# A change to a kernel

A Trainium2 kernel in raw Bass. Each change is traced through the code before it is run; then its result is given, and at the end why.

## The inputs

The reference program's inputs, by name, type and shape:

~~~text
r_dense: float32 [512, 128]
ids: int32 [512, 26]
tbl_0: float32 [12500, 128]
tbl_1: float32 [125000, 128]
tbl_2: float32 [1250, 128]
tbl_3: float32 [12500, 128]
tbl_4: float32 [1000, 128]
tbl_5: float32 [1000, 128]
tbl_6: float32 [1000, 128]
tbl_7: float32 [12500, 128]
tbl_8: float32 [12500, 128]
tbl_9: float32 [1250, 128]
tbl_10: float32 [12500, 128]
tbl_11: float32 [1250, 128]
tbl_12: float32 [1000, 128]
tbl_13: float32 [1250, 128]
tbl_14: float32 [1250, 128]
tbl_15: float32 [1250, 128]
tbl_16: float32 [1000, 128]
tbl_17: float32 [12500, 128]
tbl_18: float32 [1250, 128]
tbl_19: float32 [12500, 128]
tbl_20: float32 [12500, 128]
tbl_21: float32 [1250, 128]
tbl_22: float32 [1250, 128]
tbl_23: float32 [1000, 128]
tbl_24: float32 [1250, 128]
tbl_25: float32 [1250, 128]
W_top1: float32 [479, 512]
b_top1: float32 [512]
W_top2: float32 [512, 256]
b_top2: float32 [256]
W_top3: float32 [256, 1]
~~~

## The kernel

This version passes the check below.

~~~python
from contextlib import ExitStack
import concourse.bass as bass
from concourse import mybir
P = 128
BATCH = 512
TILES = BATCH // P
D = 128
SIZES = [12500, 125000, 1250, 12500, 1000, 1000, 1000, 12500, 12500, 1250, 12500, 1250, 1000, 1250, 1250, 1250, 1000,
         12500, 1250, 12500, 12500, 1250, 1250, 1000, 1250, 1250]
FIELDS = len(SIZES)
PLACES = FIELDS + 1
PAD = 32
SAMPLES = 4
H1 = 512
H2 = 256
ONEHOT = [4, 5, 6, 12, 16, 23, 2, 9, 11, 13, 14, 15]
K_OH = len(ONEHOT)
OH_ROWS = P
OH_CHUNKS = [-(-SIZES[f] // OH_ROWS) for f in ONEHOT]
KINDS = sorted(set(OH_CHUNKS))
MOST = max(OH_CHUNKS)
TABLES = 2
IDS = 3
HEADED = 2
HEAD = 3
PARTS = 3
HOTS = 8
GROUP = 4
CHUNKS_PER_ROW = 3
CHUNKS_BEHIND = 14
GRAMS_FIRST = {40: 1, 42: 2, 44: 3, 53: 5, 54: 6}
TILE_ROWS_FIRST = {43: (2, 0), 46: (2, 1), 50: (2, 2), 51: (2, 3)}
LAYER1_FIRST = {48: 1, 49: 2}
LAYER2_FIRST = {52: 1}
ACT_EVERY = 5
DENSE_AFTER = 5
COPIED_AFTER = 8
ROWS_AFTER = {3: [(0, 0), (0, 1)], 5: [(0, 2), (0, 3)], 7: [(1, 0)], 8: [(1, 1)], 10: [(1, 2)], 11: [(1, 3)]}
GATHERED = [f for f in range(FIELDS) if f not in ONEHOT]
PLACE_FIELDS = ONEHOT + GATHERED
FIRST = 1 + K_OH
ROW_TILES = TILES
LOOKUP_BANKS = 6
GROUPS = [(a, min(4, PLACES - a)) for a in range(FIRST, PLACES, 4)]
CHUNKS = 3
QUADS = P // PAD
LOW = FIELDS - QUADS * CHUNKS
SMALL = LOW - QUADS * CHUNKS
HIGH_ROWS = [LOW + CHUNKS * (g + 1) for g in range(QUADS)]
LOW_ROWS = [LOW - CHUNKS * g for g in range(QUADS)]
LOW_AT = [PAD - n for n in LOW_ROWS]
SMALL_AT = [PAD * (QUADS - SMALL + n) + HIGH_ROWS[QUADS - SMALL + n] for n in range(SMALL)]
MOVES = QUADS + SMALL
SHARED_MOVES = 3
PIECES = H2 // P
BLOCKS = H1 // P
BIAS_AT = PAD + HIGH_ROWS[1]
HALVES = 2
COUPLE = 2
COUPLED = PAD + FIELDS
GRAM_BANKS = 4
BANK = 512
QH = P // SAMPLES // HALVES
ACT_SAMPLES = 2
WARM_UP = 24
LOW_PARTS = {(i, OH_CHUNKS[i] // 2 + 1): (i + 1, 0, OH_CHUNKS[i + 1]) for i in range(1, K_OH - 1)}
LOW_PARTS.update({(0, 0): (0, 0, HEAD), (0, 4): (0, HEAD, OH_CHUNKS[0]), (0, 5): (1, 0, HEAD),
                  (1, 1): (1, HEAD, OH_CHUNKS[1])})
def timeline():
    steps = []
    for i in range(K_OH):
        steps.append(("onehot", 0, i))
        steps += [("rows", t, g) for t, g in ROWS_AFTER.get(i, [])]
    steps += [("gram", 0, 0), ("gram", 0, 1), ("rows", 2, 0), ("gram", 1, 0), ("gram", 1, 1), ("rows", 2, 1),
              ("dense", 0, 0), ("layer1", 0, 0), ("layer1", 0, 1), ("rows", 2, 2), ("layer2", 0, 0), ("rows", 2, 3),
              ("gram", 2, 0), ("gram", 2, 1), ("dense", 1, 0), ("layer1", 1, 0), ("layer1", 1, 1),
              ("rows", 3, 0), ("rows", 3, 1), ("layer2", 1, 0), ("rows", 3, 2), ("dense", 2, 0), ("layer1", 2, 0),
              ("layer1", 2, 1), ("rows", 3, 3), ("gram", 3, 0), ("gram", 3, 1), ("layer2", 2, 0), ("dense", 3, 0),
              ("layer1", 3, 0), ("layer2", 3, 0), ("layer3", 3, 0)]
    return steps
STEPS = timeline()
def banks_filled(step):
    return sum(kind == "rows" for kind, _, _ in STEPS[:STEPS.index(step) + 1])
def first_hot(i):
    return sum(OH_CHUNKS[:i])
def ends_group(k):
    return k % GROUP == GROUP - 1 or k + 1 in [first_hot(i + 1) for i in range(K_OH)]
def groups_used(n):
    return sum(ends_group(k) for k in range(n - 1)) + 1
def chunks_first(j):
    return min(j * CHUNKS_PER_ROW - CHUNKS_BEHIND, first_hot(K_OH))
def split_parts(i, c):
    return i + min(i, HEADED) + (1 if i >= HEADED or c < HEAD else 2)
def by_both(t, u):
    return t == TILES - 1 and u % 2 == 1
def units_ready(t, u):
    if by_both(t, u):
        return u // 2 + 1
    return t + 1 + (u // 2 if t == TILES - 1 else 0)
def by_scalar(k):
    return k % ACT_EVERY == ACT_EVERY - 1
def hots_made(k, scalar):
    return sum(by_scalar(x) == scalar for x in range(k + 1))
def dlrm_tower(nc, dense, ids, ids_oh, tbls, small, w1, w2, tail, ends, out):
    f32, f32r, i32 = mybir.dt.float32, mybir.dt.float32r, mybir.dt.int32
    ALU, ACT = mybir.AluOpType, mybir.ActivationFunctionType
    with ExitStack() as ctx:
        def sb(name, shape, dt=f32):
            return ctx.enter_context(nc.sbuf_tensor(name, shape, dt))
        def pb(name, shape):
            return ctx.enter_context(nc.psum_tensor(name, shape, f32))
        def sem(name):
            return ctx.enter_context(nc.semaphore(name))
        idx = sb("idx", [P, TILES, len(GATHERED)], i32)
        dense_t = sb("dense_t", [D, BATCH])
        rows = sb("rows", [P, ROW_TILES, len(GATHERED), D])
        XT = sb("XT", [P, BATCH, PAD])
        Zt = sb("Zt", [P, TILES, CHUNKS, P])
        Zlow = sb("Zlow", [LOW, 2, LOW, P])
        w1_sb = sb("w1_sb", [P, CHUNKS + 1, H1])
        w2_sb = sb("w2_sb", [P, BLOCKS, H2])
        tail_sb = sb("tail_sb", [P, 2, PIECES])
        ident = sb("ident", [P, P])
        h1 = sb("h1", [P, BLOCKS, P])
        h2 = sb("h2", [P, PIECES, P])
        ends_sb = sb("ends_sb", [P, 2, H2])
        h2_sum_sb = sb("h2_sum_sb", [P, H2])
        h2_part = sb("h2_part", [P, H2])
        y_column = sb("y_column", [P, TILES - 1])
        y = sb("y", [1, P])
        ids_bc = sb("ids_bc", [OH_ROWS, IDS, BATCH], i32)
        rownum_i = sb("rownum_i", [OH_ROWS, len(KINDS), MOST], i32)
        rownum = sb("rownum", [OH_ROWS, len(KINDS), MOST])
        minus_row = sb("minus_row", [OH_ROWS, len(KINDS), MOST])
        table = sb("table", [OH_ROWS, TABLES, MOST * D])
        t_hi = sb("t_hi", [OH_ROWS, PARTS, MOST * D], f32r)
        t_lo = sb("t_lo", [OH_ROWS, PARTS, MOST * D], f32r)
        hot = sb("hot", [OH_ROWS, HOTS, BATCH], f32r)
        apart = sb("apart", [OH_ROWS, 2, BATCH])
        tp = pb("tp", [P, 2, BATCH])
        work = pb("work", [P, LOOKUP_BANKS, BANK])
        gr = work[:, 0:GRAM_BANKS, :].rearrange("p (h k) (q n) -> p h (k q) n", h=HALVES, n=COUPLE * PAD)
        l2 = work[:, GRAM_BANKS, :]
        l1 = work[:, GRAM_BANKS + 1, :].rearrange("p (u b) -> p u b", b=P)
        idx_in, dense_in, w1_in, w2_in = sem("idx_in"), sem("dense_in"), sem("w1_in"), sem("w2_in")
        ids_in = [sem(f"ids_in{i}") for i in range(K_OH)]
        tail_in = [sem(f"tail_in{i}") for i in range(HEADED)]
        table_in = [sem(f"table_in{i}") for i in range(K_OH)]
        rows_in = [[sem(f"rows_in{t}_{g}") for g in range(len(GROUPS))] for t in range(TILES)]
        low_in = [sem(f"low_in{t}") for t in range(TILES)]
        tail_in_last, ends_in = sem("tail_in_last"), sem("ends_in")
        low_in_pool, y_out = sem("low_in_pool"), sem("y_out")
        ident_zero, ident_ready, xt_ready, zt_ready = (
            sem("ident_zero"), sem("ident_ready"), sem("xt_ready"), sem("zt_ready"))
        iota_ready, rownum_ready = sem("iota_ready"), sem("rownum_ready")
        hi_ready, lo_ready, apart_ready = sem("hi_ready"), sem("lo_ready"), sem("apart_ready")
        hot_dve, hot_act, hot_used = sem("hot_dve"), sem("hot_act"), sem("hot_used")
        lookup_copied, last_copied, dense_copied = sem("lookup_copied"), sem("last_copied"), sem("dense_copied")
        tp_full, tp_empty = sem("tp_full"), sem("tp_empty")
        gram_full, gram_dve, gram_act = sem("gram_full"), sem("gram_dve"), sem("gram_act")
        low_dve, low_act = sem("low_dve"), sem("low_act")
        l1_part, l1_full, h1_ready, l2_full = sem("l1_part"), sem("l1_full"), sem("h1_ready"), sem("l2_full")
        h1_act, h2_act = sem("h1_act"), sem("h2_act")
        h2_sum, h2_ready, l3_full, y_ready = sem("h2_sum"), sem("h2_ready"), sem("l3_full"), sem("y_ready")
        def lookup_bank(i):
            return work[:, i % LOOKUP_BANKS, :]
        def l1_block(t, u):
            if t < TILES - 1:
                return l1[:, u, :]
            if u < COUPLE:
                return tp[:, u, 0:P]
            return work[:, u - COUPLE, 0:P]
        def l2_block(t, v):
            if t < TILES - 1:
                return l2[:, 0:H2]
            return l1[:, 0, :] if v == 0 else work[:, GRAM_BANKS // HALVES, 0:P]
        l3 = l2[0:1, H2:H2 + P]
        block = ctx.enter_context(nc.Block())
        def low_stars(queue, t, quadrants, moved):
            queue.wait_ge(low_dve, HALVES * (t + 1))
            queue.wait_ge(low_act, HALVES * (t + 1))
            queue.wait_ge(zt_ready, 1)
            for g in quadrants:
                n = LOW_ROWS[g]
                queue.dma_start(Zt[PAD * g + LOW_AT[g]:PAD * (g + 1), t, :, :].rearrange("n c b -> n (c b)"),
                                Zlow[0:n, t % 2, n - CHUNKS:n, :].rearrange("n c b -> n (c b)")).then_inc(moved, 16)
        @block.sync
        def _(sp):
            def table_ids(i):
                if i >= IDS:
                    sp.wait_ge(hot_used, groups_used(first_hot(i - IDS + 1)))
                sp.dma_start(ids_bc[:, i % IDS, :],
                             ids_oh[i:i + 1, :].broadcast_to((OH_ROWS, BATCH))).then_inc(ids_in[i], 16)
            sp.dma_start(idx[:], ids.rearrange("p (t f) -> p t f", t=TILES)).then_inc(idx_in, 16)
            table_ids(0)
            for i in range(K_OH):
                n = OH_CHUNKS[i]
                if i >= TABLES:
                    sp.wait_ge(lo_ready, split_parts(i - TABLES, MOST))
                for part, (c0, c1) in enumerate([(0, HEAD), (HEAD, n)] if i < HEADED else [(0, n)]):
                    if i == 0 and part == 0:
                        continue
                    sp.dma_start(table[:, i % TABLES, c0 * D:c1 * D],
                                 small[i][:, c0 * D:c1 * D]).then_inc(table_in[i] if part == 0 else tail_in[i], 16)
                if i > 0:
                    table_ids(i)
                if i == DENSE_AFTER:
                    sp.dma_start(dense_t[:], dense).then_inc(dense_in, 16)
            sp.dma_start(w1_sb[:], w1).then_inc(w1_in, 16)
            sp.dma_start(w2_sb[:], w2.rearrange("(j p) k -> p j k", p=P)).then_inc(w2_in, 16)
            sp.dma_start(tail_sb[:], tail).then_inc(tail_in_last, 16)
            sp.dma_start(ends_sb[:], ends.broadcast_to((P, 2 * H2)).rearrange("p (e k) -> p e k", e=2)).then_inc(ends_in, 16)
            def result(t):
                sp.wait_ge(y_ready, t + 1)
                if t < TILES - 1:
                    sp.dma_start(out[t * P:(t + 1) * P, :], y_column[:, t:t + 1]).then_inc(y_out, 16)
                else:
                    sp.dma_start(out[t * P:(t + 1) * P, :].rearrange("p o -> o p"), y[:]).then_inc(y_out, 16)
            for t in range(TILES):
                low_stars(sp, t, range(QUADS - (SHARED_MOVES if t == TILES - 1 else 0)), low_in[t])
                for n, at in enumerate(SMALL_AT):
                    sp.dma_start(Zt[at:at + 1, t, n:SMALL, :],
                                 Zlow[n:n + 1, t % 2, n:SMALL, :]).then_inc(low_in[t], 16)
                if t:
                    result(t - 1)
            result(TILES - 1)
            sp.wait_ge(y_out, 16 * TILES)
        @block.gpsimd
        def _(pool):
            nc.gpsimd.memset(ident[:], 0.0).then_inc(ident_zero, 1)
            for v, n in enumerate(KINDS):
                nc.gpsimd.iota(rownum_i[:, v, :], pattern=[[1, MOST]], base=0,
                               channel_multiplier=n).then_inc(iota_ready, 1)
            pool.wait_ge(ident_zero, 1)
            nc.gpsimd.affine_select(out=ident[:], in_=ident[:], compare_op=ALU.not_equal, fill=1.0, base=0,
                                    pattern=[[-1, P]], channel_multiplier=1).then_inc(ident_ready, 1)
            def row_turn(j):
                if 0 < chunks_first(j) and chunks_first(j - 1) < first_hot(K_OH):
                    pool.wait_ge(hot_used, groups_used(chunks_first(j)))
                if j in GRAMS_FIRST:
                    pool.wait_ge(gram_full, GRAMS_FIRST[j])
                if j in TILE_ROWS_FIRST:
                    pool.wait_ge(tp_full, banks_filled(("rows", *TILE_ROWS_FIRST[j])))
                if j in LAYER1_FIRST:
                    pool.wait_ge(l1_part, LAYER1_FIRST[j])
                if j in LAYER2_FIRST:
                    pool.wait_ge(l2_full, LAYER2_FIRST[j])
            pool.wait_ge(idx_in, 16)
            for t in range(TILES):
                for g, (a, n) in enumerate(GROUPS):
                    for place in range(a, a + n):
                        f = PLACE_FIELDS[place - 1]
                        row_turn(t * len(GATHERED) + place - FIRST)
                        nc.gpsimd.indirect_dma_start(
                            rows[:, t, place - FIRST, :], None, tbls[f],
                            bass.IndirectOffsetOnAxis(ap=idx[:, t, place - FIRST:place - FIRST + 1], axis=0)).then_inc(rows_in[t][g], 16)
            low_stars(nc.gpsimd, TILES - 1, range(QUADS - SHARED_MOVES, QUADS), low_in_pool)
        @block.tensor
        def _(pe):
            banks, halves = 0, 0
            def from_dense(t, u):
                nc.tensor.matmul(l1_block(t, u), w1_sb[:, CHUNKS, u * P:(u + 1) * P], dense_t[:, t * P:(t + 1) * P],
                                 start=t == TILES - 1 or u == 0, stop=False)
            def from_pairs(t, u):
                for c in range(CHUNKS):
                    last = nc.tensor.matmul(l1_block(t, u), w1_sb[:, c, u * P:(u + 1) * P],
                                            Zt[:, t, c, :], start=False,
                                            stop=c == CHUNKS - 1 and (t == TILES - 1 or u == BLOCKS - 1))
                return last
            pe.wait_ge(ident_ready, 1)
            for _ in range(WARM_UP):
                nc.tensor.transpose(l1[:, 0, :], ident[:], ident[:])
            for kind, t, i in STEPS:
                tile = slice(t * P, (t + 1) * P)
                bank = banks % 2
                if kind == "rows":
                    if banks >= 2:
                        pe.wait_ge(tp_empty, banks - 1)
                    banks += 1
                if kind == "rows":
                    a, n = GROUPS[i]
                    pe.wait_ge(rows_in[t][i], 16 * n)
                    for j in range(n):
                        last = nc.tensor.transpose(tp[:, bank, j * P:(j + 1) * P],
                                                   rows[:, t, a + j - FIRST, :], ident[:])
                    last.then_inc(tp_full, 1)
                elif kind == "onehot":
                    n = OH_CHUNKS[i]
                    if i >= LOOKUP_BANKS:
                        pe.wait_ge(lookup_copied, i - LOOKUP_BANKS + 1)
                    bank = lookup_bank(i)
                    for c in range(n):
                        k = first_hot(i) + c
                        if c == 0 or (i < HEADED and c == HEAD):
                            pe.wait_ge(hi_ready, split_parts(i, c))
                            pe.wait_ge(lo_ready, split_parts(i, c))
                        pe.wait_ge(hot_act if by_scalar(k) else hot_dve, hots_made(k, by_scalar(k)))
                        nc.tensor.matmul(bank, t_hi[:, i % PARTS, c * D:(c + 1) * D], hot[:, k % HOTS, :],
                                         start=c == 0, stop=False)
                        last = nc.tensor.matmul(bank, t_lo[:, i % PARTS, c * D:(c + 1) * D],
                                                hot[:, k % HOTS, :], start=False, stop=c == n - 1)
                        if ends_group(k):
                            last.then_inc(hot_used, 1)
                elif kind == "gram":
                    pe.wait_ge(tp_empty, banks_filled(("rows", t, len(GROUPS) - 1)))
                    if halves == 0:
                        pe.wait_ge(lookup_copied, K_OH - 1)
                        pe.wait_ge(last_copied, 1)
                        pe.wait_ge(dense_copied, 1)
                        pe.wait_ge(xt_ready, 1)
                    if t == 1 and i == 0:
                        pe.wait_ge(lookup_copied, K_OH)
                    if halves >= HALVES:
                        pe.wait_ge(gram_dve, halves - HALVES + 1)
                        pe.wait_ge(gram_act, halves - HALVES + 1)
                    for q in range(QH):
                        for s in range(0, SAMPLES, COUPLE):
                            b = t * P + (i * SAMPLES + s) * QH + COUPLE * q
                            last = nc.tensor.matmul(gr[PAD * s:PAD * s + COUPLED, halves % HALVES, q, 0:COUPLE * FIELDS],
                                                    XT[:, b:b + COUPLE, :].rearrange("d s n -> d (s n)")[:, 0:COUPLED],
                                                    XT[:, b:b + COUPLE, 1:PLACES], start=True, stop=True)
                    last.then_inc(gram_full, 1)
                    halves += 1
                elif kind == "dense":
                    if t == 0:
                        pe.wait_ge(w1_in, 16)
                        pe.wait_ge(dense_in, 16)
                    elif t < TILES - 1:
                        pe.wait_ge(h1_ready, t)
                    else:
                        pe.wait_ge(gram_dve, HALVES * TILES - 1)
                        pe.wait_ge(gram_act, HALVES * TILES - 1)
                        pe.wait_ge(tp_empty, banks)
                    for u in range(BLOCKS):
                        from_dense(t, u)
                elif kind == "layer1" and t == TILES - 1:
                    pe.wait_ge(gram_dve, HALVES * TILES)
                    pe.wait_ge(gram_act, HALVES * TILES)
                    pe.wait_ge(low_in[t], 16 * (MOVES - SHARED_MOVES))
                    pe.wait_ge(low_in_pool, 16 * SHARED_MOVES)
                    for u in range(BLOCKS):
                        from_pairs(t, u).then_inc(l1_full, 1)
                elif kind == "layer1":
                    if i == 0:
                        pe.wait_ge(gram_dve, HALVES * (t + 1))
                        pe.wait_ge(gram_act, HALVES * (t + 1))
                        pe.wait_ge(low_in[t], 16 * MOVES)
                    for u in range(i * BLOCKS // 2, (i + 1) * BLOCKS // 2):
                        last = from_pairs(t, u)
                    last.then_inc(l1_part, 1)
                elif kind == "layer2" and t < TILES - 1:
                    if t == 0:
                        pe.wait_ge(w2_in, 16)
                    else:
                        pe.wait_ge(y_ready, t)
                    pe.wait_ge(h1_ready, t + 1)
                    for u in range(BLOCKS):
                        last = nc.tensor.matmul(l2_block(t, 0), h1[:, u, :], w2_sb[:, u, :], start=u == 0,
                                                stop=u == BLOCKS - 1)
                    last.then_inc(l2_full, 1)
                elif kind == "layer2":
                    for v in range(PIECES):
                        for u in range(BLOCKS):
                            if by_both(t, u):
                                pe.wait_ge(h1_act, units_ready(t, u))
                            else:
                                pe.wait_ge(h1_ready, units_ready(t, u))
                            last = nc.tensor.matmul(l2_block(t, v), w2_sb[:, u, v * P:(v + 1) * P],
                                                    h1[:, u, :], start=u == 0, stop=u == BLOCKS - 1)
                        last.then_inc(l2_full, 1)
                elif kind == "layer3":
                    for v in range(PIECES):
                        if v == 0:
                            pe.wait_ge(h2_ready, 1)
                        else:
                            pe.wait_ge(h2_act, 1)
                        last = nc.tensor.matmul(l3, tail_sb[:, 1, v:v + 1], h2[:, v, :], start=v == 0,
                                                stop=v == PIECES - 1)
                    last.then_inc(l3_full, 1)
        def column(s):
            return s % COUPLE * FIELDS
        def copy_low(copy, t, h, half, s):
            first = h * SAMPLES * QH + s // COUPLE * COUPLE * QH + s % COUPLE
            end = first + COUPLE * QH - 1
            return copy(Zlow[:, t % 2, :, first:end:COUPLE],
                        gr[PAD * s:PAD * s + LOW, half, :, column(s):column(s) + LOW].rearrange("n q m -> n m q"))
        def copy_high(copy, t, h, half, s):
            first = h * SAMPLES * QH + s // COUPLE * COUPLE * QH + s % COUPLE
            end = first + COUPLE * QH - 1
            for g, n in enumerate(HIGH_ROWS):
                last = copy(Zt[PAD * g:PAD * g + n, t, :, first:end:COUPLE],
                            gr[PAD * s:PAD * s + n, half, :, column(s) + n - CHUNKS:column(s) + n].rearrange("n q c -> n c q"))
            return last
        @block.scalar
        def _(act):
            banks, halves = 0, 0
            def high_part(i, c0, c1):
                act.wait_ge(tail_in[i] if i < HEADED and c0 else table_in[i], 16)
                if i >= PARTS:
                    act.wait_ge(hot_used, groups_used(first_hot(i - PARTS + 1)))
                nc.scalar.copy(t_hi[:, i % PARTS, c0 * D:c1 * D],
                               table[:, i % TABLES, c0 * D:c1 * D]).then_inc(hi_ready, 1)
            mine = [k for k in range(first_hot(K_OH)) if by_scalar(k)]
            table_of = [i for i in range(K_OH) for _ in range(OH_CHUNKS[i])]
            def mine_in(i):
                return [k for k in mine if table_of[k] == i]
            def distance(j):
                i = table_of[mine[j]]
                act.wait_ge(ids_in[i], 16)
                act.wait_ge(rownum_ready, 2)
                if j >= 2:
                    act.wait_ge(hot_act, j - 1)
                c = mine[j] - first_hot(i)
                nc.scalar.activation(apart[:, j % 2, :], ids_bc[:, i % IDS, :], ACT.Abs,
                                     bias=minus_row[:, KINDS.index(OH_CHUNKS[i]), c:c + 1]).then_inc(apart_ready, 1)
            def one_hot(k):
                j = mine.index(k)
                act.wait_ge(apart_ready, j + 1)
                if k >= HOTS:
                    act.wait_ge(hot_used, groups_used(k - HOTS + 1))
                nc.scalar.activation(hot[:, k % HOTS, :], apart[:, j % 2, :], ACT.Relu, bias=1.0,
                                     scale=-1.0).then_inc(hot_act, 1)
                if 0 < j < len(mine) - 1:
                    distance(j + 1)
            def copy_lookups(i):
                act.wait_ge(hot_used, groups_used(first_hot(i + 1)))
                if i == K_OH - 1:
                    nc.scalar.copy(XT[:, 0:P, 1 + i], lookup_bank(i)[:, 0:P]).then_inc(last_copied, 1)
                    nc.scalar.copy(XT[:, P:BATCH, 1 + i], lookup_bank(i)[:, P:BATCH]).then_inc(lookup_copied, 1)
                else:
                    nc.scalar.copy(XT[:, :, 1 + i], lookup_bank(i)).then_inc(lookup_copied, 1)
            nc.scalar.dma_start(table[:, 0, 0:HEAD * D], small[0][:, 0:HEAD * D]).then_inc(table_in[0], 16)
            high_part(0, 0, HEAD)
            distance(0)
            high_part(0, HEAD, OH_CHUNKS[0])
            one_hot(mine_in(0)[0])
            high_part(1, 0, HEAD)
            distance(1)
            high_part(1, HEAD, OH_CHUNKS[1])
            for kind, t, i in STEPS:
                if kind == "onehot":
                    for n, k in enumerate(mine_in(i)[1:]):
                        one_hot(k)
                        if n == 0 and i:
                            copy_lookups(i - 1)
                    if i and len(mine_in(i)) < 2:
                        copy_lookups(i - 1)
                    if i + 2 < K_OH:
                        high_part(i + 2, 0, OH_CHUNKS[i + 2])
                    if i + 1 < K_OH:
                        one_hot(mine_in(i + 1)[0])
                    if i == K_OH - 1:
                        copy_lookups(i)
                elif kind == "gram":
                    if halves == 0:
                        act.wait_ge(zt_ready, 1)
                    if i == 0 and t >= 2:
                        act.wait_ge(low_in[t - 2], 16 * MOVES)
                    act.wait_ge(gram_full, halves + 1)
                    first, second = range(SAMPLES - ACT_SAMPLES, SAMPLES)
                    copy_low(nc.scalar.copy, t, i, halves % HALVES, first)
                    copy_low(nc.scalar.copy, t, i, halves % HALVES, second).then_inc(low_act, 1)
                    if t == TILES - 1 and i == 1:
                        copy_high(nc.scalar.copy, t, 0, (halves - 1) % HALVES, second).then_inc(gram_act, 1)
                    copy_high(nc.scalar.copy, t, i, halves % HALVES, first)
                    if t < TILES - 1 or i == 1:
                        copy_high(nc.scalar.copy, t, i, halves % HALVES, second).then_inc(gram_act, 1)
                    halves += 1
                elif kind == "rows":
                    act.wait_ge(tp_full, banks_filled((kind, t, i)))
                    a, n = GROUPS[i]
                    nc.scalar.copy(
                        XT[:, t * P:(t + 1) * P, a:a + n],
                        tp[:, banks % 2, 0:n * P].rearrange("p (n b) -> p b n", n=n)).then_inc(tp_empty, 1)
                    banks += 1
                elif kind == "layer1" and t == TILES - 1:
                    act.wait_ge(l2_full, t)
                    for u in range(1, BLOCKS, 2):
                        act.wait_ge(l1_full, 1 + u)
                        nc.scalar.activation(h1[:, u, :], l1_block(t, u), ACT.Relu).then_inc(h1_act, 1)
                elif kind == "layer2" and t == TILES - 1:
                    act.wait_ge(tail_in_last, 16)
                    act.wait_ge(l2_full, t + PIECES)
                    nc.scalar.activation(h2[:, 1, :], l2_block(t, 1), ACT.Relu,
                                         bias=tail_sb[:, 0, 1:2]).then_inc(h2_act, 1)
        @block.vector
        def _(dve):
            halves = 0
            nc.vector.memset(XT[:, :, PLACES:PAD], 0.0).then_inc(xt_ready, 1)
            dve.wait_ge(iota_ready, len(KINDS))
            nc.vector.tensor_copy(rownum[:], rownum_i[:]).then_inc(rownum_ready, 1)
            nc.vector.tensor_scalar(minus_row[:], rownum_i[:], -1.0, None, ALU.mult).then_inc(rownum_ready, 1)
            dve.wait_ge(rownum_ready, 2)
            nc.vector.memset(Zt[:], 1.0).then_inc(zt_ready, 1)
            def low_part(i, c0, c1):
                dve.wait_ge(hi_ready, split_parts(i, c0))
                if i >= PARTS:
                    dve.wait_ge(hot_used, groups_used(first_hot(i - PARTS + 1)))
                nc.vector.tensor_tensor(t_lo[:, i % PARTS, c0 * D:c1 * D], table[:, i % TABLES, c0 * D:c1 * D],
                                        t_hi[:, i % PARTS, c0 * D:c1 * D].bitcast(f32),
                                        ALU.subtract).then_inc(lo_ready, 1)
            for kind, t, i in STEPS:
                if kind == "onehot":
                    dve.wait_ge(ids_in[i], 16)
                    for c in range(OH_CHUNKS[i]):
                        if (i, c) in LOW_PARTS:
                            low_part(*LOW_PARTS[i, c])
                        k = first_hot(i) + c
                        if not by_scalar(k):
                            if k >= HOTS:
                                dve.wait_ge(hot_used, groups_used(k - HOTS + 1))
                            v = KINDS.index(OH_CHUNKS[i])
                            nc.vector.tensor_scalar(hot[:, k % HOTS, :], ids_bc[:, i % IDS, :],
                                                    rownum[:, v, c:c + 1], None,
                                                    ALU.is_equal).then_inc(hot_dve, 1)
                    if i == COPIED_AFTER:
                        dve.wait_ge(dense_in, 16)
                        nc.vector.tensor_copy(XT[:, :, 0], dense_t[:]).then_inc(dense_copied, 1)
                elif kind == "gram":
                    if halves == 0:
                        dve.wait_ge(zt_ready, 1)
                    if i == 0 and t >= 2:
                        dve.wait_ge(low_in[t - 2], 16 * MOVES)
                    dve.wait_ge(gram_full, halves + 1)
                    first, second = range(SAMPLES - ACT_SAMPLES)
                    copy_low(nc.vector.tensor_copy, t, i, halves % HALVES, first)
                    copy_low(nc.vector.tensor_copy, t, i, halves % HALVES, second).then_inc(low_dve, 1)
                    if t == TILES - 1 and i == 1:
                        copy_high(nc.vector.tensor_copy, t, 0, (halves - 1) % HALVES, second).then_inc(gram_dve, 1)
                    copy_high(nc.vector.tensor_copy, t, i, halves % HALVES, first)
                    if t < TILES - 1 or i == 1:
                        copy_high(nc.vector.tensor_copy, t, i, halves % HALVES, second).then_inc(gram_dve, 1)
                    halves += 1
                elif kind == "layer1" and i == (1 if t < TILES - 1 else 0):
                    if t:
                        dve.wait_ge(l2_full, t)
                    if t < TILES - 1:
                        dve.wait_ge(l1_part, 2 * (t + 1))
                        nc.vector.tensor_scalar(h1[:], l1[:], 0.0, None, ALU.max).then_inc(h1_ready, 1)
                    else:
                        for u in range(0, BLOCKS, 2):
                            dve.wait_ge(l1_full, 1 + u)
                            nc.vector.tensor_scalar(h1[:, u, :], l1_block(t, u), 0.0, None,
                                                    ALU.max).then_inc(h1_ready, 1)
                elif kind == "layer2" and t < TILES - 1:
                    if t == 0:
                        dve.wait_ge(ends_in, 16)
                    dve.wait_ge(l2_full, t + 1)
                    nc.vector.tensor_tensor(h2_sum_sb[:], l2_block(t, 0), ends_sb[:, 0, :], ALU.add).then_inc(h2_sum, 1)
                    dve.wait_ge(h2_sum, t + 1)
                    nc.vector.scalar_tensor_tensor(out=h2_part[:], in0=h2_sum_sb[:], scalar=0.0, in1=ends_sb[:, 1, :],
                                                   op0=ALU.max, op1=ALU.mult,
                                                   accum_out=y_column[:, t:t + 1]).then_inc(y_ready, 1)
                elif kind == "layer2":
                    dve.wait_ge(tail_in_last, 16)
                    dve.wait_ge(l2_full, t + 1)
                    nc.vector.tensor_scalar(h2[:, 0, :], l2_block(t, 0), tail_sb[:, 0, 0:1], 0.0,
                                            ALU.add, ALU.max).then_inc(h2_ready, 1)
                elif kind == "layer3":
                    dve.wait_ge(l3_full, 1)
                    nc.vector.tensor_copy(y[:], l3).then_inc(y_ready, 1)
def kernel(**inputs):
    import numpy as np
    import concourse.bacc as bacc
    from concourse import mybir as mb
    from concourse.bass_utils import run_bass_kernel_spmd as run
    nc = bacc.Bacc("TRN2", target_bir_lowering=False, num_devices=1)
    place_of = {0: 0, **{f + 1: 1 + i for i, f in enumerate(PLACE_FIELDS)}}
    top1 = np.asarray(inputs["W_top1"])
    w1 = np.zeros((P, CHUNKS + 1, H1), top1.dtype)
    pairs = [sorted((place_of[n], place_of[m])) for n in range(PLACES) for m in range(n + 1, PLACES)]
    for row, (n, m) in enumerate(pairs):
        if m > LOW:
            g, c = divmod(m - LOW - 1, CHUNKS)
            w1[PAD * g + n, c] = top1[row]
        elif m > SMALL:
            g, c = divmod(m - SMALL - 1, CHUNKS)
            g = QUADS - 1 - g
            w1[PAD * g + LOW_AT[g] + n, c] = top1[row]
        else:
            w1[SMALL_AT[n], m - 1] = top1[row]
    w1[BIAS_AT, CHUNKS - 1] = np.asarray(inputs["b_top1"])
    w1[:, CHUNKS] = top1[len(pairs):]
    ids = np.asarray(inputs["ids"])
    arrays = {"dense": np.asarray(inputs["r_dense"]).T, "ids": ids[:, GATHERED].reshape(TILES, P, -1).transpose(1, 0, 2).reshape(P, -1), "ids_oh": ids[:, ONEHOT].T, "w1": w1, "w2": inputs["W_top2"],
              "tail": np.stack([np.asarray(inputs["b_top2"]).reshape(PIECES, P).T,
                                np.asarray(inputs["W_top3"]).reshape(PIECES, P).T], axis=1),
              "ends": np.concatenate([np.asarray(inputs["b_top2"]).reshape(1, H2),
                                      np.asarray(inputs["W_top3"]).reshape(1, H2)], axis=1)}
    arrays.update({f"tbl_{f}": inputs[f"tbl_{f}"] for f in GATHERED})
    for i, f in enumerate(ONEHOT):
        padded = np.zeros((OH_ROWS * OH_CHUNKS[i], D), np.asarray(inputs[f"tbl_{f}"]).dtype)
        padded[:SIZES[f]] = np.asarray(inputs[f"tbl_{f}"])
        arrays[f"small_{i}"] = padded.reshape(OH_ROWS, OH_CHUNKS[i] * D)
    arrays = {n: np.ascontiguousarray(a) for n, a in arrays.items()}
    aps = {n: nc.dram_tensor(n, a.shape, mb.dt.from_np(a.dtype), kind="ExternalInput").ap() for n, a in arrays.items()}
    out = nc.dram_tensor("y_out_dram", (BATCH, 1), mb.dt.float32, kind="ExternalOutput").ap()
    dlrm_tower(nc, aps["dense"], aps["ids"], aps["ids_oh"], {f: aps[f"tbl_{f}"] for f in GATHERED},
               [aps[f"small_{i}"] for i in range(K_OH)], aps["w1"], aps["w2"], aps["tail"], aps["ends"], out)
    r = run(nc, [arrays], core_ids=[0])
    return r.results[0]["y_out_dram"]
~~~

## The check

Each version is built for the chip and then run in the instruction-level simulator with its race detector on. The run must end, and the outputs must be finite and agree with the reference within bounds. A version can fail by a data race, a semaphore race, a deadlock, NaN or inf, wrong values, a read of memory that it has not written, or a refusal by the build. The simulator fills memory that was never written with NaN and refuses most reads of bytes that still belong to an earlier tile. The race detector takes semaphore waits and drains, with what follows from them, as order. Queue order serves between TensorE's matmuls and transposes, except in the row-tile case below; on another engine it does not order a compute instruction's write after an earlier compute instruction's read, whatever the distance. It also counts as data races, when nothing orders them, two engines on one PSUM bank and 32-partition quadrant, reads included; two matmuls from different row tiles of one tiling mode into one bank and quadrant; and two Pool instructions in which different Q7 cores both read or both write the same 16 partitions, the cores being counted from each operand's start partition. A wait on an engine's compute instruction covers its earlier compute instructions. Most reads of SBUF or PSUM bytes last written under another tensor's name are refused, padding included.

## Change 1, to the kernel above

~~~diff
--- before.py
+++ after.py
@@ -19,7 +19,7 @@
 OH_CHUNKS = [-(-SIZES[f] // OH_ROWS) for f in ONEHOT]
 KINDS = sorted(set(OH_CHUNKS))
 MOST = max(OH_CHUNKS)
-TABLES = 2
+TABLES = 3
 IDS = 3
 HEADED = 2
 HEAD = 3
@@ -74,9 +74,9 @@
     steps += [("gram", 0, 0), ("gram", 0, 1), ("rows", 2, 0), ("gram", 1, 0), ("gram", 1, 1), ("rows", 2, 1),
               ("dense", 0, 0), ("layer1", 0, 0), ("layer1", 0, 1), ("rows", 2, 2), ("layer2", 0, 0), ("rows", 2, 3),
               ("gram", 2, 0), ("gram", 2, 1), ("dense", 1, 0), ("layer1", 1, 0), ("layer1", 1, 1),
-              ("rows", 3, 0), ("rows", 3, 1), ("layer2", 1, 0), ("rows", 3, 2), ("dense", 2, 0), ("layer1", 2, 0),
-              ("layer1", 2, 1), ("rows", 3, 3), ("gram", 3, 0), ("gram", 3, 1), ("layer2", 2, 0), ("dense", 3, 0),
-              ("layer1", 3, 0), ("layer2", 3, 0), ("layer3", 3, 0)]
+              ("rows", 3, 0), ("rows", 3, 1), ("rows", 3, 2), ("dense", 2, 0), ("layer1", 2, 0), ("layer1", 2, 1),
+              ("rows", 3, 3), ("gram", 3, 0), ("gram", 3, 1), ("layer2", 1, 0), ("layer2", 2, 0), ("dense", 3, 0),
+              ("layer1", 3, 0), ("layer2", 3, 0), ("turn", 0, 0), ("layer3", 3, 0)]
     return steps
 STEPS = timeline()
 def banks_filled(step):
@@ -121,13 +121,13 @@
         w2_sb = sb("w2_sb", [P, BLOCKS, H2])
         tail_sb = sb("tail_sb", [P, 2, PIECES])
         ident = sb("ident", [P, P])
-        h1 = sb("h1", [P, BLOCKS, P])
+        h1 = sb("h1", [P, 2, BLOCKS, P])
         h2 = sb("h2", [P, PIECES, P])
         ends_sb = sb("ends_sb", [P, 2, H2])
         h2_sum_sb = sb("h2_sum_sb", [P, H2])
-        h2_part = sb("h2_part", [P, H2])
         y_column = sb("y_column", [P, TILES - 1])
         y = sb("y", [1, P])
+        y_rows = sb("y_rows", [TILES - 1, P])
         ids_bc = sb("ids_bc", [OH_ROWS, IDS, BATCH], i32)
         rownum_i = sb("rownum_i", [OH_ROWS, len(KINDS), MOST], i32)
         rownum = sb("rownum", [OH_ROWS, len(KINDS), MOST])
@@ -162,6 +162,7 @@
         l1_part, l1_full, h1_ready, l2_full = sem("l1_part"), sem("l1_full"), sem("h1_ready"), sem("l2_full")
         h1_act, h2_act = sem("h1_act"), sem("h2_act")
         h2_sum, h2_ready, l3_full, y_ready = sem("h2_sum"), sem("h2_ready"), sem("l3_full"), sem("y_ready")
+        turn_full, rows_ready, last_ready = sem("turn_full"), sem("rows_ready"), sem("last_ready")
         def lookup_bank(i):
             return work[:, i % LOOKUP_BANKS, :]
         def l1_block(t, u):
@@ -172,9 +173,10 @@
             return work[:, u - COUPLE, 0:P]
         def l2_block(t, v):
             if t < TILES - 1:
-                return l2[:, 0:H2]
-            return l1[:, 0, :] if v == 0 else work[:, GRAM_BANKS // HALVES, 0:P]
-        l3 = l2[0:1, H2:H2 + P]
+                return l2[:, 0:H2] if t < TILES - 2 else work[:, GRAM_BANKS + 1, 0:H2]
+            return work[:, GRAM_BANKS - 1 - v, 0:P]
+        l3 = tp[0:1, 0, P:2 * P]
+        y_turned = tp[0:TILES - 1, 1, P:2 * P]
         block = ctx.enter_context(nc.Block())
         def low_stars(queue, t, quadrants, moved):
             queue.wait_ge(low_dve, HALVES * (t + 1))
@@ -210,21 +212,16 @@
             sp.dma_start(w2_sb[:], w2.rearrange("(j p) k -> p j k", p=P)).then_inc(w2_in, 16)
             sp.dma_start(tail_sb[:], tail).then_inc(tail_in_last, 16)
             sp.dma_start(ends_sb[:], ends.broadcast_to((P, 2 * H2)).rearrange("p (e k) -> p e k", e=2)).then_inc(ends_in, 16)
-            def result(t):
-                sp.wait_ge(y_ready, t + 1)
-                if t < TILES - 1:
-                    sp.dma_start(out[t * P:(t + 1) * P, :], y_column[:, t:t + 1]).then_inc(y_out, 16)
-                else:
-                    sp.dma_start(out[t * P:(t + 1) * P, :].rearrange("p o -> o p"), y[:]).then_inc(y_out, 16)
             for t in range(TILES):
                 low_stars(sp, t, range(QUADS - (SHARED_MOVES if t == TILES - 1 else 0)), low_in[t])
                 for n, at in enumerate(SMALL_AT):
                     sp.dma_start(Zt[at:at + 1, t, n:SMALL, :],
                                  Zlow[n:n + 1, t % 2, n:SMALL, :]).then_inc(low_in[t], 16)
-                if t:
-                    result(t - 1)
-            result(TILES - 1)
-            sp.wait_ge(y_out, 16 * TILES)
+            sp.wait_ge(rows_ready, 1)
+            sp.dma_start(out[0:(TILES - 1) * P, :].rearrange("(t p) o -> t (p o)", t=TILES - 1), y_rows[:]).then_inc(y_out, 16)
+            sp.wait_ge(last_ready, 1)
+            sp.dma_start(out[(TILES - 1) * P:BATCH, :].rearrange("p o -> o p"), y[:]).then_inc(y_out, 16)
+            sp.wait_ge(y_out, 16 * 2)
         @block.gpsimd
         def _(pool):
             nc.gpsimd.memset(ident[:], 0.0).then_inc(ident_zero, 1)
@@ -234,6 +231,7 @@
             pool.wait_ge(ident_zero, 1)
             nc.gpsimd.affine_select(out=ident[:], in_=ident[:], compare_op=ALU.not_equal, fill=1.0, base=0,
                                     pattern=[[-1, P]], channel_multiplier=1).then_inc(ident_ready, 1)
+            nc.gpsimd.memset(Zt[:], 1.0).then_inc(zt_ready, 1)
             def row_turn(j):
                 if 0 < chunks_first(j) and chunks_first(j - 1) < first_hot(K_OH):
                     pool.wait_ge(hot_used, groups_used(chunks_first(j)))
@@ -351,11 +349,11 @@
                 elif kind == "layer2" and t < TILES - 1:
                     if t == 0:
                         pe.wait_ge(w2_in, 16)
-                    else:
-                        pe.wait_ge(y_ready, t)
+                    elif t == 1:
+                        pe.wait_ge(y_ready, 1)
                     pe.wait_ge(h1_ready, t + 1)
                     for u in range(BLOCKS):
-                        last = nc.tensor.matmul(l2_block(t, 0), h1[:, u, :], w2_sb[:, u, :], start=u == 0,
+                        last = nc.tensor.matmul(l2_block(t, 0), h1[:, t % 2, u, :], w2_sb[:, u, :], start=u == 0,
                                                 stop=u == BLOCKS - 1)
                     last.then_inc(l2_full, 1)
                 elif kind == "layer2":
@@ -366,7 +364,7 @@
                             else:
                                 pe.wait_ge(h1_ready, units_ready(t, u))
                             last = nc.tensor.matmul(l2_block(t, v), w2_sb[:, u, v * P:(v + 1) * P],
-                                                    h1[:, u, :], start=u == 0, stop=u == BLOCKS - 1)
+                                                    h1[:, t % 2, u, :], start=u == 0, stop=u == BLOCKS - 1)
                         last.then_inc(l2_full, 1)
                 elif kind == "layer3":
                     for v in range(PIECES):
@@ -377,6 +375,9 @@
                         last = nc.tensor.matmul(l3, tail_sb[:, 1, v:v + 1], h2[:, v, :], start=v == 0,
                                                 stop=v == PIECES - 1)
                     last.then_inc(l3_full, 1)
+                elif kind == "turn":
+                    pe.wait_ge(y_ready, TILES - 1)
+                    nc.tensor.transpose(y_turned, y_column[:], ident[:]).then_inc(turn_full, 1)
         def column(s):
             return s % COUPLE * FIELDS
         def copy_low(copy, t, h, half, s):
@@ -445,10 +446,10 @@
                             copy_lookups(i - 1)
                     if i and len(mine_in(i)) < 2:
                         copy_lookups(i - 1)
+                    if i + 1 < K_OH:
+                        one_hot(mine_in(i + 1)[0])
                     if i + 2 < K_OH:
                         high_part(i + 2, 0, OH_CHUNKS[i + 2])
-                    if i + 1 < K_OH:
-                        one_hot(mine_in(i + 1)[0])
                     if i == K_OH - 1:
                         copy_lookups(i)
                 elif kind == "gram":
@@ -474,10 +475,10 @@
                         tp[:, banks % 2, 0:n * P].rearrange("p (n b) -> p b n", n=n)).then_inc(tp_empty, 1)
                     banks += 1
                 elif kind == "layer1" and t == TILES - 1:
-                    act.wait_ge(l2_full, t)
+                    act.wait_ge(l2_full, t - 1)
                     for u in range(1, BLOCKS, 2):
                         act.wait_ge(l1_full, 1 + u)
-                        nc.scalar.activation(h1[:, u, :], l1_block(t, u), ACT.Relu).then_inc(h1_act, 1)
+                        nc.scalar.activation(h1[:, t % 2, u, :], l1_block(t, u), ACT.Relu).then_inc(h1_act, 1)
                 elif kind == "layer2" and t == TILES - 1:
                     act.wait_ge(tail_in_last, 16)
                     act.wait_ge(l2_full, t + PIECES)
@@ -491,7 +492,6 @@
             nc.vector.tensor_copy(rownum[:], rownum_i[:]).then_inc(rownum_ready, 1)
             nc.vector.tensor_scalar(minus_row[:], rownum_i[:], -1.0, None, ALU.mult).then_inc(rownum_ready, 1)
             dve.wait_ge(rownum_ready, 2)
-            nc.vector.memset(Zt[:], 1.0).then_inc(zt_ready, 1)
             def low_part(i, c0, c1):
                 dve.wait_ge(hi_ready, split_parts(i, c0))
                 if i >= PARTS:
@@ -499,11 +499,23 @@
                 nc.vector.tensor_tensor(t_lo[:, i % PARTS, c0 * D:c1 * D], table[:, i % TABLES, c0 * D:c1 * D],
                                         t_hi[:, i % PARTS, c0 * D:c1 * D].bitcast(f32),
                                         ALU.subtract).then_inc(lo_ready, 1)
+            def end_tile(t):
+                if t == 0:
+                    dve.wait_ge(ends_in, 16)
+                else:
+                    dve.wait_ge(y_ready, t)
+                dve.wait_ge(l2_full, t + 1)
+                nc.vector.tensor_tensor(h2_sum_sb[:], l2_block(t, 0), ends_sb[:, 0, :], ALU.add).then_inc(h2_sum, 1)
+                dve.wait_ge(h2_sum, t + 1)
+                nc.vector.scalar_tensor_tensor(out=h2_sum_sb[:], in0=h2_sum_sb[:], scalar=0.0, in1=ends_sb[:, 1, :],
+                                               op0=ALU.max, op1=ALU.mult,
+                                               accum_out=y_column[:, t:t + 1]).then_inc(y_ready, 1)
+            low_part(*LOW_PARTS[0, 0])
             for kind, t, i in STEPS:
                 if kind == "onehot":
                     dve.wait_ge(ids_in[i], 16)
                     for c in range(OH_CHUNKS[i]):
-                        if (i, c) in LOW_PARTS:
+                        if (i, c) in LOW_PARTS and i + c:
                             low_part(*LOW_PARTS[i, c])
                         k = first_hot(i) + c
                         if not by_scalar(k):
@@ -532,33 +544,31 @@
                         copy_high(nc.vector.tensor_copy, t, i, halves % HALVES, second).then_inc(gram_dve, 1)
                     halves += 1
                 elif kind == "layer1" and i == (1 if t < TILES - 1 else 0):
-                    if t:
-                        dve.wait_ge(l2_full, t)
+                    if t >= 2:
+                        dve.wait_ge(l2_full, t - 1)
                     if t < TILES - 1:
                         dve.wait_ge(l1_part, 2 * (t + 1))
-                        nc.vector.tensor_scalar(h1[:], l1[:], 0.0, None, ALU.max).then_inc(h1_ready, 1)
+                        nc.vector.tensor_scalar(h1[:, t % 2, :, :], l1[:], 0.0, None, ALU.max).then_inc(h1_ready, 1)
                     else:
                         for u in range(0, BLOCKS, 2):
                             dve.wait_ge(l1_full, 1 + u)
-                            nc.vector.tensor_scalar(h1[:, u, :], l1_block(t, u), 0.0, None,
+                            nc.vector.tensor_scalar(h1[:, t % 2, u, :], l1_block(t, u), 0.0, None,
                                                     ALU.max).then_inc(h1_ready, 1)
-                elif kind == "layer2" and t < TILES - 1:
-                    if t == 0:
-                        dve.wait_ge(ends_in, 16)
-                    dve.wait_ge(l2_full, t + 1)
-                    nc.vector.tensor_tensor(h2_sum_sb[:], l2_block(t, 0), ends_sb[:, 0, :], ALU.add).then_inc(h2_sum, 1)
-                    dve.wait_ge(h2_sum, t + 1)
-                    nc.vector.scalar_tensor_tensor(out=h2_part[:], in0=h2_sum_sb[:], scalar=0.0, in1=ends_sb[:, 1, :],
-                                                   op0=ALU.max, op1=ALU.mult,
-                                                   accum_out=y_column[:, t:t + 1]).then_inc(y_ready, 1)
-                elif kind == "layer2":
+                            if u == 0:
+                                end_tile(TILES - 2)
+                elif kind == "layer2" and t < TILES - 2:
+                    end_tile(t)
+                elif kind == "layer2" and t == TILES - 1:
                     dve.wait_ge(tail_in_last, 16)
                     dve.wait_ge(l2_full, t + 1)
                     nc.vector.tensor_scalar(h2[:, 0, :], l2_block(t, 0), tail_sb[:, 0, 0:1], 0.0,
                                             ALU.add, ALU.max).then_inc(h2_ready, 1)
                 elif kind == "layer3":
                     dve.wait_ge(l3_full, 1)
-                    nc.vector.tensor_copy(y[:], l3).then_inc(y_ready, 1)
+                    nc.vector.tensor_copy(y[:], l3).then_inc(last_ready, 1)
+                elif kind == "turn":
+                    dve.wait_ge(turn_full, 1)
+                    nc.vector.tensor_copy(y_rows[:], y_turned).then_inc(rows_ready, 1)
 def kernel(**inputs):
     import numpy as np
     import concourse.bacc as bacc
~~~

### Trace

1. The hunks in order.
 - `TABLES` 2 to 3: `table` gains a slot; the sync wait on `lo_ready` lags by 3.
 - `timeline()`: layer2 of tile 1 moves behind gram (3,1); a "turn" step precedes layer3.
 - Allocations: `h1` gets two slots, `h2_part` goes, `y_rows` [3,128] comes.
 - New semaphores `turn_full`, `rows_ready`, `last_ready`.
 - `l2_block`: tile 2 uses work bank 5, tile 3 uses banks 3 and 2; `l3` moves to tp bank 0, `y_turned` to tp bank 1.
 - sync: four result DMAs become two.
 - Pool: takes the `Zt` memset.
 - PE: layer2's `y_ready` wait only at t=1, h1 slots, a transpose of `y_column`.
 - ACT: `one_hot` and `high_part` swap; `l2_full` wait becomes t-1.
 - DVE: memset gone, first `low_part` hoisted, `end_tile` updates `h2_sum_sb` in place, end of tile 2 inside layer1 of tile 3, turn copy.

2. Does SBUF still fit? Chunks are 8 or 10, so MOST=10. Bytes per partition: idx 224, dense_t 2048, rows 28672, XT 65536, Zt 6144, Zlow 2·14·128·4=14336, w1 8192, w2 4096, tail 16, ident 512, h1 4096, h2 1024, ends 2048, h2_sum 1024, y_column 12, y 512, y_rows 512, ids_bc 6144, three rownum arrays 240, table 15360, t_hi 15360, t_lo 15360, hot 16384, apart 4096. The sum is 211948. The Trainium skill's SBUF page gives 224 KiB less 16 KiB of scratch, about 208 KiB = 212992. About 1 KB remains, and rounding the small tensors to 32 bytes costs about 84. It fits, narrowly; small builder constants are not printed.

3. Table slots. Load i waits `split_parts(i - TABLES, MOST)`: i=3 waits for `lo_ready` 2 (both parts of table 0), i=4 for 4, i=11 for table 8, 8+2+1=11. `low_part` waits on `hi_ready` first, so ACT's read of the slot is covered too. i=2 goes into unused slot 2. All users index `i % TABLES`.

4. Can the ACT swap deadlock? At step i, `one_hot` of the first scalar chunk k of table i+1 waits `groups_used(k - HOTS + 1)`, the group holding chunk k-8. As k ≤ first_hot(i+1)+4, that group ends by the last chunk of table i. Table i's hots by ACT are already issued; DVE in step i runs `low_part(i+1)`, which needs `high_part(i+1)`, issued at the end of ACT's step i-1. First trip: k=9 needs group 1, chunk 3, which needs DVE's `low_part(0,3,8)` at c=4 and `hi_ready` 2, both reachable. The following `distance` may need `ids_in[i+2]`; sync's load waits there concern table i-1 only. At i=11 neither call runs. No cycle.

5. Hoisted `low_part(0,0,3)` waits `hi_ready` 1 and does not read ids. In the loop `and i + c` skips exactly (0,0), since (0,4), (0,5) and (1,1) give nonzero sums. `lo_ready` keeps its count and order.

6. `Zt` memset on Pool: who might touch `Zt` earlier? DVE and ACT both wait `zt_ready` at halves 0; `low_stars` waits it; PE reads after `gram_dve`, which follows DVE's wait. Its Pool neighbours write `ident` and `rows`, other bytes, and every memset operand starts at partition 0. The target is SBUF, legal for Pool. One increment, one value waited.

7. h1 slots. Tile 2 overwrites slot 0 after `l2_full` 1 (layer2 of tile 0); tile 3 overwrites slot 1 after `l2_full` 2 on both DVE and ACT. Layer2 of tile 1 reads slot 1, late, just before that. Tile 1's first write to slot 1 needs nothing. Shapes: `h1[:, t % 2, :, :]` and `l1[:]` are both [128,4,128].

8. Bank 5 for layer2 of tile 2: is tile 2's l1 still being read there? The matmuls wait `h1_ready` 3, the increment of that read. Next bank 5 access is `end_tile(2)` after `l2_full` 3; PE then works in tp, 0, 1, 3 and 2. Bank 4: layer2 of tile 1 waits `y_ready` 1, covering `end_tile(0)`'s read. `end_tile(1)` reads bank 4 while PE fills bank 5: separate banks.

9. Tile 3 banks. Dense writes tp 0 and 1 after `tp_empty` 16, and banks 0 and 1 after gram counts 7, which follow the copies of half 0. Layer2 writes banks 3 and 2, gram half 1; layer1 waited both gram counts at 8 beforehand. DVE reads bank 3 after `l2_full` 4 while PE fills bank 2; ACT waits 5 for bank 2.

10. `y_turned` in tp bank 1 and `l3` in tp bank 0 share banks with l1 blocks 1 and 0. Could ACT still be reading block 1 when the turn writes? PE passed `h1_act` 1 and 2 within layer2 of tile 3, and `h1_ready` 4 and 5, so both readers are done. Clearing bits there costs nothing, because both sums are consumed. During DVE's `y_turned` read, PE writes only bank 0.

11. Turn shapes: in [128,3], identity [128,128], output in.T @ identity = [3,128]; all fp32, K=128, partition 0. `y_column`'s three columns are written by `accum_out`, and PE waits `y_ready` 3.

12. In-place `scalar_tensor_tensor`: output and in0 are the same pattern, fp32, so each element is read before its own write. The next `tensor_tensor` into `h2_sum_sb` waits `y_ready` t, closing the write-after-read; `h2_sum` t+1 closes the inner dependence.

13. Order at the tail. DVE: gram (3,1), `end_tile(1)`, h1 u=0, `end_tile(2)`, h1 u=2, h2, turn copy, l3 copy. PE: layer2 1, layer2 2, dense, layer1, layer2 3, turn, layer3. Layer2 3's u=2 needs `h1_ready` 5, after `end_tile(2)`, whose `l2_full` 3 came earlier on PE. The turn needs `y_ready` 3, already behind it. No cycle. Pool's `row_turn` waits name only counters met before rows (3,2); the moved layer2 1 is `l2_full` 2, which Pool never needs.

14. Outputs: `out[0:384]` seen as [3,128] matches `y_rows`, row t being tile t; the last 128 come from `y`. `y_out` reaches 32 and is waited once, at the end.

15. Weighing: no fault stands. The riskiest new access is the turn's write into tp bank 1, closed by `pe.wait_ge(h1_act, units_ready(t, u))`; the SBUF total with about 1 KB spare is the remaining doubt. The forecast is that the version passes.

Verdict before the run: it passes the check (chance of passing: 88 in 100).

### Result

The version passed the check. It also gave the right result on a Trainium2 chip.

## Why change 1 passed

A near version failed with a data race:

~~~text
RaceCondition: Single-core race (core 0)
WRITE(h2_sum_sb) without proper synchronization with prior op WRITE(h2_sum_sb) which is DVE instruction #192, but this WRITE is only synchronized with DVE instructions through #191.
[cut]
~~~

From that version to this one:

~~~diff
--- before.py
+++ after.py
@@ -503,4 +503,6 @@
                 if t == 0:
                     dve.wait_ge(ends_in, 16)
+                else:
+                    dve.wait_ge(y_ready, t)
                 dve.wait_ge(l2_full, t + 1)
                 nc.vector.tensor_tensor(h2_sum_sb[:], l2_block(t, 0), ends_sb[:, 0, :], ALU.add).then_inc(h2_sum, 1)
~~~

The easiest place to break was `h2_sum_sb`. The change drops `h2_part`, so `scalar_tensor_tensor(out=h2_sum_sb[:], ...)` now writes the buffer that the next tile's `tensor_tensor` overwrites. Both run on VectorE, whose queue order the check does not accept as order.

In the kernel before the change the product went to `h2_part`, and `pe.wait_ge(y_ready, t)` before layer2 of tiles 1 and 2 ordered DVE through `l2_full`. The change keeps that PE wait only under `elif t == 1`. Tile 1's `end_tile` is still covered that way. For tile 2, `dve.wait_ge(l2_full, t + 1)` carries nothing about tile 1's product.

The line that holds it is the `else` branch, `dve.wait_ge(y_ready, t)`: at t=2 it waits for the increment of tile 1's `scalar_tensor_tensor`.

The near version lacks exactly that branch. Its message reports a WRITE of `h2_sum_sb` against a prior WRITE, DVE #192, with order only through #191. The pair is tile 2's `tensor_tensor` and tile 1's `scalar_tensor_tensor`: counted from 1 without the waits, 190 VectorE instructions precede `end_tile(1)`, so #191 is tile 1's `tensor_tensor`, already waited through `h2_sum`, and #192 is its `scalar_tensor_tensor`. The rule comes from the message and the check: a VectorE write needs a semaphore path or an explicit drain between it and an earlier VectorE write to the same bytes.

The trace in hindsight. The forecast was right. Step 12 decided it: it names the in-place output and the `y_ready` wait of t that orders the next `tensor_tensor`. It calls the hazard only a "write-after-read"; the message names the write-after-write on the same bytes, which the same wait closes. It also does not notice that PE's narrowed wait makes the line necessary at t=2.

Recounted: 211948 bytes plus 84 of rounding against about 208 KiB; `lo_ready` waits 2, 4 and 11; `tp_empty` 16; gram counts 7 and 8; `h1_ready` 4 and 5; `y_out` 32.

The pass settles the SBUF doubt of steps 2 and 15. Step 15 ranked the turn's write as riskiest; the near run points to `h2_sum_sb`.

To carry over. When a change makes a VectorE instruction write in place into a scratch buffer reused per tile, and also thins another engine's waits, check for each tile that a semaphore path or an explicit drain stands between the previous tile's last write and the next tile's first write.
